# Relative-position attention and a binary-weight feed-forward, added to the input

A Trainium2 kernel in Tile, and a series of changes to it. Each change is traced through the code, then its result is given.

The setup phase normalises `x` twice, projects queries, keys and positions into fp16 high and low halves and values into F32, all stored in DRAM, and runs the binary feed-forward batch by batch in F32R. Attention walks 512 units, each four query rows of every 128-row chunk for all 16 batches of one head, with scores held keys-on-partitions in one of three pairs of PSUM banks `s_t[n % 3]`. For each unit VectorE takes the maximum over the key chunks, TensorE transposes it, VectorE finishes the maximum over keys and negates it, TensorE adds that back into the scores, and ScalarE writes exponentials into `eT`. Sixteen units form a pair entry whose `eT` tile is multiplied by `v_t`, where a column of ones gives the softmax denominator. TensorE, VectorE and ScalarE keep the written order during attention, the framework's tracked dependencies supply the waits, and a last loop divides, projects with `wo_sb` and adds the stored residual.

## The inputs

The reference program's inputs, by name, type and shape:

~~~text
L0_attn_x: float32 [16, 512, 128]
L0_attn_ln_g: float32 [128]
L0_attn_ln_b: float32 [128]
L0_attn_Wq: float32 [128, 128]
L0_attn_bq: float32 [128]
L0_attn_Wk: float32 [128, 128]
L0_attn_bk: float32 [128]
L0_attn_Wv: float32 [128, 128]
L0_attn_bv: float32 [128]
L0_attn_Wp: float32 [128, 128]
L0_attn_Wo: float32 [128, 128]
L0_attn_bo: float32 [128]
L0_attn_u_bias: float32 [16, 8]
L0_attn_v_bias: float32 [16, 8]
L0_ffn_k0: bool [256, 512]
L0_ffn_k1: bool [512, 512]
L0_ffn_k2: bool [512, 128]
L0_ffn_s0: float32 []
L0_ffn_s1: float32 []
L0_ffn_s2: float32 []
~~~

## The kernel

This version passes the check below.

~~~python
import math
from contextlib import ExitStack
import concourse.bass as bass
import concourse.tile as tile
from concourse import mybir
from concourse.masks import make_identity
from concourse._compat import with_exitstack
F32 = mybir.dt.float32
F32R = mybir.dt.float32r
F16 = mybir.dt.float16
U8 = mybir.dt.uint8
I32 = mybir.dt.int32
AF = mybir.ActivationFunctionType
ALU = mybir.AluOpType
AX = mybir.AxisListType
B, S, D, H, DH = 16, 512, 128, 16, 8
P = 128
NC = S // P
DF = 512
NF = DF // P
VW = DH + 1
EPS = 1e-5
ORDERED = {mybir.EngineType.PE, mybir.EngineType.DVE, mybir.EngineType.Activation}
NU = P // 4
UL = 8
NL = NU // UL
UP = NU // 2
NQ = S // 4
LO_OFF, UP_OFF = S - 4, P - 4
WIN = LO_OFF + P
WIND = UP_OFF + P
PAD = P + 1
LN_MAX = 11.5
def attention_order():
    cycles = UP // 2
    last = H * NU // 2
    for c in range(last + 1 + cycles):
        even, odd = 2 * c, 2 * c + 1
        if c < last:
            yield "A", even
            yield "B", even
        if 0 < c <= last:
            yield "T", odd - 2
        if c < last:
            yield "M", even
            yield "A", odd
        if c > cycles:
            yield "V", *divmod(c - 1 - cycles, cycles)
        if c < last:
            yield "T", even
        if 0 < c <= last:
            yield "S", odd - 2
        if c < last:
            yield "B", odd
            yield "M", odd
            yield "S", even
@with_exitstack
def rel_attention_and_binary_ffn(
    ctx: ExitStack,
    tc: tile.TileContext,
    x,
    ln_g,
    ln_b,
    Wq,
    bq,
    Wk,
    bk,
    Wv,
    bv,
    Wp,
    Wo,
    bo,
    u_bias,
    v_bias,
    k0,
    k1,
    k2,
    s0,
    s1,
    s2,
    peT,
    out,
):
    nc = tc.nc
    scale = DH ** -0.5
    const = ctx.enter_context(tc.tile_pool(name="const", bufs=1))
    dram = ctx.enter_context(tc.tile_pool(name="dram", bufs=1, space=bass.MemoryType.DRAM))
    def cst(name, shape, dt=F32):
        return const.tile(shape, dt, tag=name, name=name)
    def scr(name, shape, dt):
        return dram.tile(shape, dt, tag=name, name=name)
    qu_scr = scr("qu_scr", [4, DH * H, B, S], F16)
    qv_scr = scr("qv_scr", [4, DH * H, 5, NL, NC, UL, B], F16)
    k_scr = scr("k_scr", [4, DH * H, B, S], F16)
    p_scr = scr("p_scr", [4, DH * H, 2, WIN + 4], F16)
    pd_scr = scr("pd_scr", [4, DH * H, 2, 2, WIND + 1], F16)
    v_scr = scr("v_scr", [P, H, B, NC * VW], F32)
    rden_scr = scr("rden_scr", [B, H, S], F32)
    sum_scr = scr("sum_scr", [B, H, VW, 2, 2 * P], F32)
    res_scr = [scr(f"res_scr_{b}", [P, NC, D], F32) for b in range(B)]
    Q_PARTS, K_PARTS = ((0, 2), (1, 3)), ((0, 1), (2, 3))
    ident = cst("ident", [P, P])
    ident_r = cst("ident_r", [P, P], F32R)
    wo_sb = cst("wo_sb", [P, D])
    e_scale = cst("e_scale", [P, 1])
    k_t = [cst(f"k_{n}", [P, 4, S], F16) for n in range(2)]
    win = [cst(f"win_{n}", [P, 2, WIN], F16) for n in range(2)]
    win_d = [cst(f"win_d_{n}", [P, 2, WIND], F16) for n in range(2)]
    qc_t = [cst(f"qc_{n}", [P, 4, 4, P], F16) for n in range(2)]
    qp_t = [cst(f"qp_{n}", [P, 2, 4, NC, UL, B], F16) for n in range(2)]
    qd_t = [cst(f"qd_{n}", [P, 2, 2, NC, UL, B], F16) for n in range(2)]
    v_t = [cst(f"v_{n}", [P, B * NC * VW + 32], F32) for n in range(2)]
    with ExitStack() as pre:
        setup = pre.enter_context(tc.tile_pool(name="setup", bufs=1))
        work = pre.enter_context(tc.tile_pool(name="work", bufs=2))
        ps = pre.enter_context(tc.tile_pool(name="ps", bufs=1, space=bass.MemoryType.PSUM))
        def psw(name, tag="w", bufs=3):
            return ps.tile([P, 512], F32, tag=tag, name=name, bufs=bufs)
        def sts(name, shape, dt=F32):
            return setup.tile(shape, dt, tag=name, name=name)
        def load(name, src, shape, dt=F32, eng=nc.sync):
            t = sts(name, shape, dt)
            eng.dma_start(t, src)
            return t
        xn_all = {}
        def load_x(b):
            xn_all[b] = work.tile([P, NC, D], F32, tag="xn", name=f"xn_{b}", bufs=XB)
            nc.sync.dma_start(xn_all[b], x[b].rearrange("(c p) d -> p c d", p=P))
        XB = 6
        for b in range(2):
            load_x(b)
        s_cols = sts("s_cols", [P, 3])
        for n, src in enumerate((s0, s1, s2)):
            nc.scalar.dma_start(s_cols[:, n : n + 1], src.partition_broadcast(P))
        k0_r = load("k0_r", k0.rearrange("(t p) f -> p t f", p=P), [P, 2, DF], U8, nc.scalar)
        k1_r = load("k1_r", k1.rearrange("(t p) f -> p t f", p=P), [P, NF, DF], U8, nc.scalar)
        rows = sts("rows", [6, P])
        for n, src in ((0, bq), (1, bk), (4, ln_g), (5, ln_b)):
            nc.scalar.dma_start(rows[n : n + 1, :], src.rearrange("(o d) -> o d", o=1))
        for n, src in ((2, u_bias), (3, v_bias)):
            nc.scalar.dma_start(rows[n : n + 1, :], src.rearrange("h (o d) -> o h d", o=1))
        wq_sb = load("wq_sb", Wq, [P, D])
        wk_sb = load("wk_sb", Wk, [P, D])
        wp_sb = load("wp_sb", Wp, [P, D])
        bias_bc = sts("bias_bc", [P, 4, D])
        for n, src in enumerate((bq, bk)):
            nc.sync.dma_start(bias_bc[:, n, :], src.partition_broadcast(P))
        for n, src in enumerate((u_bias, v_bias)):
            nc.sync.dma_start(bias_bc[:, n + 2, :], src.rearrange("h d -> (h d)").partition_broadcast(P))
        wv_sb = load("wv_sb", Wv, [P, D])
        bv_sb = load("bv_sb", bv.partition_broadcast(P), [P, D])
        k2_r = load("k2_r", k2.rearrange("(t p) f -> p t f", p=P), [P, NF, D], U8, nc.scalar)
        pe_sb = work.tile([P, S], F32, tag="res", name="pe_sb")
        nc.sync.dma_start(pe_sb, peT)
        bo_sb = load("bo_sb", bo.partition_broadcast(P), [P, D])
        for b in range(2, XB):
            load_x(b)
        nc.sync.dma_start(wo_sb, Wo)
        make_identity(nc, ident)
        st1 = sts("st1", [P, B, NC, 2])
        st2 = sts("st2", [P, B, NC, 2])
        def row_stats(b, src, st):
            for c in range(NC):
                bn = work.tile([P, 6], F32, tag="bn", name=f"bn_{b}_{c}", bufs=4)
                nc.vector.bn_stats(bn, src[:, c, :])
                nc.vector.bn_aggr(st[:, b, c, :], bn)
            var = st[:, b, :, 1]
            v, r, t = (
                work.tile([P, NC], F32, tag=name, name=f"{name}_{b}")
                for name in ("var", "root", "step")
            )
            nc.vector.tensor_scalar(v, var, EPS, None, ALU.add)
            nc.scalar.activation(r, v, AF.Sqrt)
            nc.vector.reciprocal(r, r)
            nc.vector.tensor_tensor(t, v, r, ALU.mult)
            nc.vector.tensor_tensor(t, t, r, ALU.mult)
            nc.vector.tensor_scalar(t, t, -0.5, 1.5, ALU.mult, ALU.add)
            nc.vector.tensor_tensor(var, r, t, ALU.mult)
        def normalize(dst, src, st):
            nc.vector.tensor_scalar(dst, src, st[:, 0:1], st[:, 1:2], ALU.subtract, ALU.mult)
        def norm(b):
            xn = xn_all[b]
            row_stats(b, xn, st1)
            for c in range(NC):
                normalize(xn[:, c, :], xn[:, c, :], st1[:, b, c, :])
        norm(0)
        nc.vector.tensor_copy(ident_r, ident)
        sgn = sts("sgn", [P, 3])
        tmp3 = sts("tmp3", [P, 3])
        nc.vector.tensor_scalar(sgn, s_cols, 0.0, None, ALU.is_gt)
        nc.vector.tensor_scalar(tmp3, s_cols, 0.0, None, ALU.is_lt)
        nc.vector.tensor_tensor(sgn, sgn, tmp3, ALU.subtract)
        nc.vector.tensor_tensor(tmp3, s_cols, sgn, ALU.mult)
        f_c = sts("f_c", [P, 1])
        nc.vector.tensor_tensor(f_c, tmp3[:, 0:1], tmp3[:, 1:2], ALU.mult)
        nc.vector.tensor_tensor(f_c, f_c, s_cols[:, 2:3], ALU.mult)
        nc.vector.tensor_scalar(f_c, f_c, 4.0, None, ALU.mult)
        sg2 = sts("sg2", [P, 2])
        nc.vector.tensor_scalar(sg2, sgn[:, 0:2], 2.0, None, ALU.mult)
        w0_sb = sts("w0_sb", [P, 1, DF], F32R)
        w1_sb = sts("w1_sb", [P, NF, DF], F32R)
        w2_sb = sts("w2_sb", [P, NF, D], F32R)
        kd = work.tile([P, DF], F32, tag="ffo", name="kd")
        nc.vector.tensor_tensor(kd, k0_r[:, 0, :], k0_r[:, 1, :], ALU.subtract)
        nc.vector.tensor_scalar(w0_sb[:, 0, :], kd, sg2[:, 0:1], None, ALU.mult)
        for t in range(NF):
            nc.vector.tensor_scalar(
                w1_sb[:, t, :], k1_r[:, t, :], sg2[:, 1:2], sgn[:, 1:2], ALU.mult, ALU.subtract
            )
        wq_d, wk_d, wp_d = (sts(name, [P, D]) for name in ("wq_d", "wk_d", "wp_d"))
        rows_d = sts("rows_d", [6, P])
        nc.vector.tensor_copy(rows_d, rows)
        def by_feature(t):
            return t.rearrange("p (h d) -> p d h", d=DH)
        def of_feature(t):
            return t.rearrange("p (d h) -> p d h", h=H)
        for dst, src in ((rows_d[:4], rows[:4]), (wq_d, wq_sb), (wk_d, wk_sb), (wp_d, wp_sb)):
            nc.vector.tensor_copy(of_feature(dst), by_feature(src))
        cols = sts("cols", [P, 6])
        pt = psw("ptr_rows")
        nc.tensor.transpose(pt[:, :6], rows_d, ident[:6, :6])
        nc.vector.tensor_copy(cols, pt[:, :6])
        g_c, b_c = cols[:, 4:5], cols[:, 5:6]
        ab = work.tile([P, 2 * D], F32, tag="x2", name="ab")
        t_abs = sts("t_abs", [P, 3])
        w_abs = sts("w_abs", [P, 3, D])
        for dst, src in (
            (t_abs[:, 0:2], cols[:, 4:6]),
            (w_abs[:, 0, :], wq_sb),
            (w_abs[:, 1, :], wk_sb),
            (w_abs[:, 2, :], wp_sb),
            (bias_bc, bias_bc),
        ):
            nc.scalar.activation(dst, src, AF.Abs)
        nc.vector.tensor_scalar(t_abs[:, 2:3], t_abs[:, 0:1], LN_MAX, None, ALU.mult)
        nc.vector.tensor_tensor(t_abs[:, 2:3], t_abs[:, 2:3], t_abs[:, 1:2], ALU.add)
        nc.vector.memset(ab[:, D:], 1.0)
        nc.vector.tensor_scalar(ab[:, :D], ab[:, D:], t_abs[:, 2:3], None, ALU.mult)
        pb = psw("bounds")
        nc.tensor.matmul(
            pb[:, : 2 * D], lhsT=ab[:, :D], rhs=w_abs[:, 0:2, :], start=True, stop=True
        )
        nc.tensor.matmul(pb[:, 2 * D : 3 * D], lhsT=ab[:, D:], rhs=w_abs[:, 2, :], start=True, stop=True)
        bnd = w_abs
        nc.vector.tensor_copy(bnd, pb[:, : 3 * D].rearrange("p (n d) -> p n d", n=3))
        nc.vector.tensor_tensor(bnd[:, 0:2, :], bnd[:, 0:2, :], bias_bc[:, 0:2, :], ALU.add)
        for n in range(2):
            nc.vector.tensor_tensor(bnd[:, 0, :], bnd[:, 0, :], bias_bc[:, 2 + n, :], ALU.add)
        bmax = sts("bmax", [P, 2])
        nc.vector.tensor_reduce(bmax[:, 0:1], bnd[:, 0, :], AX.X, ALU.max)
        nc.vector.tensor_reduce(bmax[:, 1:2], bnd[:, 1:3, :], AX.XY, ALU.max)
        nc.vector.tensor_scalar(bmax, bmax, 2.0 ** -30, 2.0 ** 60, ALU.max, ALU.min)
        nc.vector.tensor_scalar(
            bmax.bitcast(I32), bmax.bitcast(I32), 0x7F800000, None, ALU.bitwise_and
        )
        pw = sts("pw", [P, 2])
        nc.vector.reciprocal(pw, bmax)
        nc.vector.tensor_scalar(pw, pw, 2.0 ** 13, None, ALU.mult)
        k_mul = pw[:, 1:2]
        q_mul = sts("q_mul", [P, 1])
        nc.vector.tensor_scalar(q_mul, pw[:, 0:1], scale, None, ALU.mult)
        nc.vector.tensor_tensor(e_scale, bmax[:, 0:1], bmax[:, 1:2], ALU.mult)
        nc.vector.tensor_scalar(e_scale, e_scale, 2.0 ** -26, None, ALU.mult)
        b_cols = sts("b_cols", [P, 3])
        nc.vector.tensor_tensor(b_cols[:, 0:1], cols[:, 0:1], cols[:, 2:3], ALU.add)
        nc.vector.tensor_tensor(b_cols[:, 1:2], cols[:, 0:1], cols[:, 3:4], ALU.add)
        nc.vector.tensor_scalar(b_cols[:, 0:2], b_cols[:, 0:2], q_mul, None, ALU.mult)
        nc.vector.tensor_tensor(b_cols[:, 2:3], cols[:, 1:2], k_mul, ALU.mult)
        nc.vector.tensor_scalar(w2_sb, k2_r, 2.0, -1.0, ALU.mult, ALU.add)
        def positions():
            pp = psw("pp")
            nc.tensor.matmul(pp, lhsT=wp_d, rhs=pe_sb, start=True, stop=True)
            p32 = work.tile([P, S], F32, tag="t32", name="p32", bufs=3)
            nc.scalar.activation(p32, pp, AF.Identity, scale=k_mul)
            halves_to(p32, *[t[:, PAD : PAD + S] for t in p_half])
        def windows():
            for n in range(2):
                for part in K_PARTS[n]:
                    for side, x0, d0 in ((0, PAD, PAD + S - P + 2), (1, 0, PAD - P + 1)):
                        nc.sync.dma_start(p_scr[part, :, side], p_half[n][:, x0 : x0 + WIN + 4])
                        for t in range(2):
                            nc.sync.dma_start(
                                pd_scr[part, :, side, t], p_half[n][:, d0 - 2 * t : d0 - 2 * t + WIND + 1]
                            )
        p_half = [sts(f"p_half_{n}", [P, PAD + S + PAD], F16) for n in range(2)]
        qv_all = [sts(f"qv_{n}", [P, 4, NQ, B], F16) for n in range(2)]
        v_b = [sts(f"v_b_{n}", [P, H, NC, VW]) for n in range(2)]
        for t in v_b:
            nc.gpsimd.memset(t, 1.0)
        for n in range(2):
            for t in (p_half[n], qc_t[n], qp_t[n], qd_t[n], v_t[n]):
                nc.gpsimd.memset(t, 0.0)
        x2T = {}
        pq_of = {}
        def halves_to(src, hi, lo):
            nc.scalar.copy(hi, src)
            nc.gpsimd.tensor_tensor(lo, src, hi, ALU.subtract)
        def norm2(b):
            row_stats(b, xn_all[b], st2)
            x2 = work.tile([P, NC, D], F32, tag="x2", name=f"x2_{b}")
            for c in range(NC):
                normalize(x2[:, c, :], xn_all[b][:, c, :], st2[:, b, c, :])
            x2T[b] = x2
        def transposed2(b):
            x2 = x2T[b]
            x2T[b] = work.tile([P, S], F32, tag="x2T", name=f"x2T_{b}")
            pt = psw(f"pt2_{b}")
            for c in range(NC):
                nc.tensor.transpose(pt[:, c * P : (c + 1) * P], x2[:, c, :], ident)
            nc.scalar.activation(x2T[b], pt, AF.Identity, bias=b_c, scale=g_c)
        def scaled(b, n, src):
            mul = k_mul if n == 2 else q_mul
            t = work.tile([P, S], F32, tag="t32", name=f"t32_{b}_{n}", bufs=3)
            dst = t
            if n < 2:
                src = src.rearrange("p (a l m) -> p l a m", a=NC, l=NL)
                dst = t.rearrange("p (l a m) -> p l a m", l=NL, a=NC)
            nc.scalar.activation(dst, src, AF.Identity, bias=b_cols[:, n : n + 1], scale=mul)
            return t
        def stored(b, t, dst, parts):
            hv = [work.tile([P, S], F16, tag=f"hv{m}", name=f"hv{m}_{b}", bufs=3) for m in range(2)]
            halves_to(t, *hv)
            for m in range(2):
                for part in parts[m]:
                    nc.sync.dma_start(dst[part, :, b, :], hv[m])
        def project_q(b):
            pq = psw(f"pq_{b}")
            nc.tensor.matmul(pq, lhsT=wq_d, rhs=x2T[b], start=True, stop=True)
            tu, tv = scaled(b, 0, pq), scaled(b, 1, pq)
            stored(b, tu, qu_scr, Q_PARTS)
            halves_to(tv.rearrange("p (q r) -> p r q", r=4), *[q[:, :, :, b] for q in qv_all])
        def project_k(b):
            pk = psw(f"pk_{b}")
            nc.tensor.matmul(pk, lhsT=wk_d, rhs=x2T[b], start=True, stop=True)
            stored(b, scaled(b, 2, pk), k_scr, K_PARTS)
        def project_v(b):
            pv = psw(f"pv_{b}")
            for c in range(NC):
                nc.tensor.matmul(
                    pv[:, c * D : (c + 1) * D],
                    lhsT=x2T[b][:, c * P : (c + 1) * P],
                    rhs=wv_sb,
                    start=True,
                    stop=True,
                )
            vb = v_b[b % 2]
            nc.vector.tensor_tensor(
                vb[:, :, :, :DH].rearrange("p h c d -> p c h d"),
                pv.rearrange("p (c h d) -> p c h d", c=NC, d=DH),
                bv_sb.rearrange("p (h d) -> p h d", d=DH).unsqueeze(1).to_broadcast([P, NC, H, DH]),
                ALU.add,
            )
            nc.sync.dma_start(v_scr[:, :, b, :], vb.rearrange("p h c w -> p h (c w)"))
        def relaid():
            for n in range(2):
                after = work.tile([P, NL * NC, UL, B], F16, tag="after", name=f"after_{n}", bufs=1)
                first = qv_all[n][:, 0].rearrange("p (x u) b -> p x u b", u=UL)
                end = NL * NC - NC
                nc.scalar.copy(after[:, :, : UL - 1], first[:, :, 1:])
                nc.scalar.copy(after[:, :end, UL - 1], first[:, NC:, 0])
                nc.scalar.copy(after[:, end : end + NC - 1, UL - 1], first[:, 1:NC, 0])
                nc.vector.memset(after[:, end + NC - 1, UL - 1], 0.0)
                for part in Q_PARTS[n]:
                    dst = qv_scr[part].rearrange("f r l a u b -> f r (l a u b)")
                    nc.sync.dma_start(dst[:, :4], qv_all[n].rearrange("p r q b -> p r (q b)"))
                    nc.sync.dma_start(dst[:, 4], after.rearrange("p x u b -> p (x u b)"))
        acts = {}
        def split(src, name, tag, bufs, relu=False):
            hi = work.tile([P, S], F32R, tag=f"{tag}h", name=f"hi_{name}", bufs=bufs)
            lo = work.tile([P, S], F32R, tag=f"{tag}l", name=f"lo_{name}", bufs=bufs)
            if relu:
                nc.scalar.activation(hi, src, AF.Relu)
                nc.vector.scalar_tensor_tensor(lo, src, 0.0, hi, ALU.max, ALU.subtract)
            else:
                nc.scalar.copy(hi, src)
                nc.vector.tensor_tensor(lo, src, hi, ALU.subtract)
            return hi, lo
        def ffn_in(b):
            pt = psw(f"ptn_{b}", "f", 5)
            for c in range(NC):
                nc.tensor.transpose(pt[:, c * P : (c + 1) * P], xn_all[b][:, c, :], ident)
            acts[b, 0] = [split(pt, f"x_{b}", "x", 2)]
            if b + XB < B:
                load_x(b + XB)
        def ffn_layer(b, layer, f):
            w = (w0_sb, w1_sb, w2_sb)[layer]
            h = acts[b, layer]
            ph = psw(f"ph{layer}_{b}_{f}", "f", 5)
            n = len(h)
            for m in range(2):
                for t in range(n):
                    nc.tensor.matmul(
                        ph,
                        lhsT=w[:, t, f * P : (f + 1) * P],
                        rhs=h[t][m],
                        start=(m == 0 and t == 0),
                        stop=(m == 1 and t == n - 1),
                    )
            if layer < 2:
                part = split(ph, f"{layer}_{b}_{f}", f"h{layer}", 5 - layer, relu=True)
                acts.setdefault((b, layer + 1), []).append(part)
            else:
                o = work.tile([P, S], F32, tag="ffo", name=f"ffo_{b}")
                nc.scalar.activation(o, ph, AF.Copy, scale=f_c)
                acts[b, 3] = o
                res = work.tile([P, NC, D], F32, tag="res", name=f"res_{b}")
                nc.sync.dma_start(res, x[b].rearrange("(c p) d -> p c d", p=P))
                nc.gpsimd.tensor_tensor(res, res, bo_sb.unsqueeze(1).to_broadcast([P, NC, D]), ALU.add)
                acts[b, 4] = res
        def ffn_out(b):
            o, res = acts[b, 3], acts[b, 4]
            pt = psw(f"pto_{b}", "f", 5)
            for c in range(NC):
                nc.tensor.transpose(pt[:, c * P : (c + 1) * P], o[:, c * P : (c + 1) * P], ident)
            nc.vector.tensor_tensor(res, pt.rearrange("p (c d) -> p c d", c=NC), res, ALU.add)
            nc.sync.dma_start(res_scr[b], res)
        queue = [lambda: norm2(0), lambda: norm(1), lambda: transposed2(0), positions]
        for b in range(B):
            if b + 1 < B:
                queue.append(lambda b=b: norm2(b + 1))
            queue.append(lambda b=b: project_q(b))
            if b + 2 < B:
                queue.append(lambda b=b: norm(b + 2))
            queue.append(lambda b=b: project_k(b))
            if b + 1 < B:
                queue.append(lambda b=b: transposed2(b + 1))
            queue.append(lambda b=b: project_v(b))
        queue.extend((relaid, windows))
        rate, due = len(queue) / (12 * 5), 0.0
        def more():
            nonlocal due
            due += rate
            while due >= 1 and queue:
                queue.pop(0)()
                due -= 1
        ffn_in(0)
        for f in range(NF):
            ffn_layer(0, 0, f)
            queue.pop(0)()
        for b in range(B):
            if b + 1 < B:
                ffn_in(b + 1)
            for f in range(NF):
                ffn_layer(b, 1, f)
                more()
            if b > 0:
                ffn_out(b - 1)
            if b + 1 < B:
                for f in range(NF):
                    ffn_layer(b + 1, 0, f)
            more()
            ffn_layer(b, 2, 0)
        ffn_out(B - 1)
    big_end = ExitStack()
    big = big_end.enter_context(tc.tile_pool(name="big", bufs=1))
    wk = big_end.enter_context(tc.tile_pool(name="wk", bufs=2))
    def load_head(h):
        m = h % 2
        src = p_scr.rearrange("t (d h) s j -> (t d) h s j", h=H)[:, h]
        src_d = pd_scr.rearrange("t (d h) s n j -> (t d) h s n j", h=H)[:, h]
        for n in range(4):
            rows_n = slice(32 * n, 32 * n + 32)
            nc.sync.dma_start(
                k_t[m][rows_n], k_scr.rearrange("t (d h) b j -> (t d) h b j", h=H)[:, h, n::4, :]
            )
            nc.sync.dma_start(win[m][rows_n], src[:, :, 3 - n : 3 - n + WIN])
            r, side = n // 2, n % 2
            nc.sync.dma_start(win_d[m][rows_n], src_d[:, side, :, 1 - r : 1 - r + WIND])
        nc.sync.dma_start(v_t[m][:, : B * NC * VW], v_scr[:, h].rearrange("p b f -> p (b f)"))
    def load_queries(h, l):
        m = l % 2
        qv = qv_scr.rearrange("t (d h) r l a u b -> (t d) h r l (a u b)", h=H)[:, h, :, l]
        qu = qu_scr.rearrange("t (d h) b i -> (t d) h b i", h=H)[:, h]
        for n in range(4):
            rows_n = slice(32 * n, 32 * n + 32)
            nc.sync.dma_start(qc_t[m][rows_n, :, n, :], qu[:, n::4, l * P : (l + 1) * P])
            nc.sync.dma_start(
                qp_t[m][rows_n, :, n].rearrange("p s a u b -> p s (a u b)"), qv[:, n : n + 2]
            )
            r, side = n // 2, n % 2
            nc.sync.dma_start(
                qd_t[m][rows_n, :, r].rearrange("p t a u b -> p t (a u b)"),
                qv[:, r + side : r + side + 3 : 2],
            )
    with ExitStack() as att:
        att.enter_context(tc.manual_schedule(engines=ORDERED))
        ps_s = att.enter_context(tc.tile_pool(name="ps_s", bufs=1, space=bass.MemoryType.PSUM))
        ps_t = att.enter_context(tc.tile_pool(name="ps_t", bufs=1, space=bass.MemoryType.PSUM))
        ps_a = att.enter_context(tc.tile_pool(name="ps_a", bufs=1, space=bass.MemoryType.PSUM))
        s_t = [
            [ps_s.tile([P, 2, NC, B, 4], F32, tag=f"s_{n}_{m}", name=f"s_{n}_{m}") for m in range(2)]
            for n in range(3)
        ]
        def scores(n, half, st):
            h, u = st["h"], st["u"]
            sp = st["ps"][half]
            blocks = sp.rearrange("p c a b r -> p (c a) b r")
            kt = k_t[h % 2]
            m = (u // UL) % 2
            qc = qc_t[m].rearrange("p g b (a i) -> p g b a i", a=NC)
            qp, qd = qp_t[m], qd_t[m]
            ul = u % UL
            for c in (2 * half, 2 * half + 1):
                for g in range(4):
                    nc.tensor.matmul(
                        sp[:, c % 2, :, 4 * g : 4 * g + 4, :].rearrange("p a b r -> p b a r"),
                        lhsT=kt[:, g, c * P : (c + 1) * P],
                        rhs=qc[:, g, :, :, 4 * ul : 4 * ul + 4],
                        start=(c % 2 == 0 and g == 0),
                        stop=False,
                        skip_group_check=True,
                    )
            for side, off, dist in ((0, LO_OFF, range(-1, -NC, -1)), (1, UP_OFF, range(1, NC))):
                for d in dist:
                    cs = [c for c in (2 * half, 2 * half + 1) if 0 <= c - d < NC]
                    if not cs:
                        continue
                    x0 = (cs[0] % 2) * NC + cs[0] - d
                    y0 = off + d * P - 4 * u
                    nc.tensor.matmul(
                        blocks[:, x0 : x0 + (NC + 1) * (len(cs) - 1) + 1 : NC + 1].rearrange(
                            "p x b r -> p x r b"
                        ),
                        lhsT=win[h % 2][:, side, y0 : y0 + P],
                        rhs=qp[:, side, :, cs[0] - d : cs[-1] - d + 1, ul, :].rearrange(
                            "p r a b -> p a r b"
                        ),
                        start=False,
                        stop=False,
                        skip_group_check=True,
                    )
            for t in range(2):
                x0 = 2 * half
                nc.tensor.matmul(
                    blocks[:, x0 : x0 + NC + 2 : NC + 1, :, 2 * t : 2 * t + 2].rearrange(
                        "p x b r -> p x r b"
                    ),
                    lhsT=win_d[h % 2][:, t, UP_OFF - 4 * u : WIND - 4 * u],
                    rhs=qd[:, t, :, 2 * half : 2 * half + 2, ul, :].rearrange("p r a b -> p a r b"),
                    start=False,
                    stop=False,
                    skip_group_check=True,
                )
        def flat(t):
            return t.rearrange("p c a b r -> p c (a b r)")
        def max_first(n, st):
            st["m"] = wk.tile([P, 2 * P], F32R, tag="m", name=f"m_{n}", bufs=3)
            nc.vector.tensor_reduce(
                st["m"], flat(st["ps"][0]).rearrange("p c x -> p x c"), AX.X, ALU.max
            )
        def max_second(n, st):
            for c in range(2):
                nc.vector.tensor_tensor(st["m"], flat(st["ps"][1])[:, c], st["m"], ALU.max)
        def max_over_rows(n, st):
            pt = ps_t.tile([P, 2, P], F32R, tag="t", name=f"pm_{n}")
            for f in range(2):
                nc.tensor.transpose(pt[:, f, :], st["m"][:, f * P : (f + 1) * P], ident_r)
            nm = wk.tile([P, 2], F32R, tag="nm", name=f"nm_{n}")
            nc.vector.tensor_reduce(nm, pt, AX.X, ALU.max, negate=True)
            st["nm"] = nm
        def shift(n, st):
            for half in range(2):
                for f in range(2):
                    nc.tensor.matmul(
                        flat(st["ps"][half])[:, :, f * P : (f + 1) * P],
                        lhsT=st["nm"][:, f : f + 1].to_broadcast([P, P]),
                        rhs=ident_r.unsqueeze(1).to_broadcast([P, 2, P]),
                        start=False,
                        stop=(f == 1),
                        skip_group_check=True,
                    )
        def exponentials(n, st):
            i0 = 4 * (st["u"] % UP)
            for half in range(2):
                cs = slice(2 * half, 2 * half + 2)
                nc.scalar.activation(
                    st["eT"][:, cs, :, :, i0 : i0 + 4].rearrange("p c a b r -> p (c a b) r"),
                    st["ps"][half].rearrange("p c a b r -> p (c a b) r"),
                    AF.Exp,
                    scale=e_scale,
                )
        def weighted(pair, k):
            h = pair["h"]
            g, c = k // NC, k % NC
            if g % 2 == 0 and c == 0:
                pair["pa"] = ps_a.tile([P, 2, 2 * P], F32, tag="a", name=f"pa_{pair['n']}_{g}")
            for r in range(4):
                b = 4 * g + r
                v0 = (b * NC + c) * VW
                nc.tensor.matmul(
                    pair["pa"][32 * r : 32 * r + 32, g % 2],
                    lhsT=v_t[h % 2][:, v0 : v0 + 32],
                    rhs=pair["eT"][:, c, :, b, :],
                    start=(g % 2 == 0 and c == 0),
                    stop=(g % 2 == 1 and c == NC - 1),
                    skip_group_check=True,
                )
        def stored_sums(pair, half):
            h, up = pair["h"], pair["up"]
            av = wk.tile([P, 2, 2 * P], F32, tag="av", name=f"av_{pair['n']}_{half}")
            nc.scalar.copy(av, pair["pa"])
            for r in range(4):
                nc.sync.dma_start(
                    sum_scr[8 * half + r : 8 * half + 8 : 4, h, :, up, :].rearrange("g w i -> w g i"),
                    av[32 * r : 32 * r + VW],
                )
        def inverted_sums(h, half):
            bs = slice(8 * half, 8 * half + 8)
            t = wk.tile([P, S // 16], F32, tag="den", name=f"den_{h}_{half}", bufs=4)
            nc.sync.dma_start(
                t, sum_scr[bs, h, DH].rearrange("b u i -> b (u i)").rearrange("b (q m) -> b q m", q=16)
            )
            def rest():
                nc.vector.reciprocal(t, t)
                nc.sync.dma_start(rden_scr[bs, h].rearrange("b (q m) -> b q m", q=16), t)
            return rest
        loads = [(h, l) for h in range(H) for l in range(NL)]
        load_head(0)
        load_queries(0, 0)
        load_queries(0, 1)
        units, pairs, later = {}, {}, []
        for op, n, *k in attention_order():
            if op == "A":
                h, u = n // NU, n % NU
                if u % UP == 0:
                    pairs[n // UP] = {
                        "n": n // UP,
                        "h": h,
                        "up": u // UP,
                        "eT": big.tile([P, NC, NC, B, 64], F32, tag="eT", name=f"eT_{n}", bufs=2),
                    }
                units[n] = {"h": h, "u": u, "eT": pairs[n // UP]["eT"], "ps": s_t[n % 3]}
                scores(n, 0, units[n])
                max_first(n, units[n])
                nl = n // UL + 1
                if u % UL == 1 and 2 <= nl < len(loads):
                    if nl % NL == 0:
                        load_head(nl // NL)
                    load_queries(*loads[nl])
            elif op == "B":
                scores(n, 1, units[n])
            elif op == "M":
                max_second(n, units[n])
            elif op == "T":
                max_over_rows(n, units[n])
            elif op == "S":
                shift(n, units[n])
                exponentials(n, units.pop(n))
            else:
                for m in range(2):
                    weighted(pairs[n], 2 * k[0] + m)
                if k[0] % 4 == 1 and later:
                    later.pop(0)()
                if k[0] % 4 == 3:
                    stored_sums(pairs[n], k[0] // 4)
                    if n % 2 == 1:
                        later.append(inverted_sums(pairs[n]["h"], k[0] // 4))
        for rest in later:
            rest()
    big_end.close()
    with tc.tile_pool(name="ps_o", bufs=4, space=bass.MemoryType.PSUM) as ps_o:
        last = ctx.enter_context(tc.tile_pool(name="last", bufs=6))
        for b in range(B):
            raw, rden, hT, res = (
                last.tile([P, S], F32, tag=name, name=f"{name}_{b}")
                for name in ("raw", "rden", "hT", "res")
            )
            nc.sync.dma_start(raw, sum_scr[b, :, :DH].rearrange("h w u i -> h w (u i)"))
            nc.scalar.dma_start(rden, rden_scr[b].unsqueeze(1).to_broadcast([H, DH, S]))
            nc.sync.dma_start(res, res_scr[b].rearrange("p c d -> p (c d)"))
            eng = nc.vector if b % 2 else nc.gpsimd
            eng.tensor_tensor(
                hT.rearrange("p (a u i) -> p a u i", a=NC, u=2),
                raw.rearrange("p (u a i) -> p a u i", u=2, a=NC),
                rden.rearrange("p (u a i) -> p a u i", u=2, a=NC),
                ALU.mult,
            )
            po = ps_o.tile([P, S], F32, tag="po", name=f"po_{b}")
            for c in range(NC):
                cs = slice(c * P, (c + 1) * P)
                nc.tensor.matmul(po[:, cs], lhsT=hT[:, cs], rhs=wo_sb, start=True, stop=True)
            nc.vector.tensor_tensor(res, po, res, ALU.add)
            nc.sync.dma_start(
                out[b].rearrange("(c p) d -> p c d", p=P), res.rearrange("p (c d) -> p c d", c=NC)
            )
_NAMES = [
    "L0_attn_x", "L0_attn_ln_g", "L0_attn_ln_b", "L0_attn_Wq", "L0_attn_bq", "L0_attn_Wk",
    "L0_attn_bk", "L0_attn_Wv", "L0_attn_bv", "L0_attn_Wp", "L0_attn_Wo", "L0_attn_bo",
    "L0_attn_u_bias", "L0_attn_v_bias", "L0_ffn_k0", "L0_ffn_k1", "L0_ffn_k2", "L0_ffn_s0",
    "L0_ffn_s1", "L0_ffn_s2",
]
def _encoding():
    import numpy as np
    div = np.exp(np.arange(0, D, 2, dtype=np.float32) * np.float32(-math.log(10000.0) / D))
    ang = (np.arange(S, dtype=np.float32)[:, None] * div.astype(np.float32)).astype(np.float64)
    pe = np.stack([np.sin(ang), np.cos(ang)], axis=-1).reshape(S, D)
    return np.ascontiguousarray(pe.T.astype(np.float32))
def kernel(**inputs):
    import numpy as _np
    import concourse.bacc as _bacc
    import concourse.tile as _tile
    from concourse import mybir as _mybir
    from concourse.bass_utils import run_bass_kernel_spmd as _run
    nc = _bacc.Bacc("TRN2", target_bir_lowering=False, num_devices=1)
    arrays, args = {}, []
    def give(name, a):
        arrays[name] = a
        args.append(nc.dram_tensor(name, a.shape, _mybir.dt.from_np(a.dtype), kind="ExternalInput").ap())
    for name in _NAMES:
        a = _np.ascontiguousarray(inputs[name])
        give(f"in_{name}_dram", a)
    give("const_peT_dram", _encoding())
    args.append(nc.dram_tensor("out_0_dram", (B, S, D), F32, kind="ExternalOutput").ap())
    with _tile.TileContext(nc) as tc:
        rel_attention_and_binary_ffn(tc, *args)
    r = _run(nc, [arrays], core_ids=[0])
    return r.results[0]["out_0_dram"]
~~~

## The check

Each version is built for the chip and then run in the instruction-level simulator with its race detector on. The run must end, and the outputs must be finite and agree with the reference within bounds. A version can fail by a data race (a PSUM bank conflict among them), a semaphore race, a deadlock, NaN or inf, wrong values, a read of memory that it has not written, or a refusal by the build. The simulator fills memory that was never written with NaN and refuses most reads of bytes that still belong to an earlier tile. Tile gives a tile its slot at its first write; tiles of one tag take their slots in the order in which the code first writes them, while other ready work may be reordered; a deadlock over slots is found when the kernel is built.

## Change 1, to the kernel above

~~~diff
--- before.py
+++ after.py
@@ -8,6 +8,7 @@
 F32 = mybir.dt.float32
 F32R = mybir.dt.float32r
 F16 = mybir.dt.float16
+BF16 = mybir.dt.bfloat16
 U8 = mybir.dt.uint8
 I32 = mybir.dt.int32
 AF = mybir.ActivationFunctionType
@@ -30,30 +31,20 @@
 WIN = LO_OFF + P
 WIND = UP_OFF + P
 PAD = P + 1
+STEPS = "A0 G1- H1- F0 B0 A1 G0 T1- N1- H0 F1 V X1- T0 N0 Y1- B1 X0 Y0"
 LN_MAX = 11.5
 def attention_order():
     cycles = UP // 2
     last = H * NU // 2
     for c in range(last + 1 + cycles):
-        even, odd = 2 * c, 2 * c + 1
-        if c < last:
-            yield "A", even
-            yield "B", even
-        if 0 < c <= last:
-            yield "T", odd - 2
-        if c < last:
-            yield "M", even
-            yield "A", odd
-        if c > cycles:
-            yield "V", *divmod(c - 1 - cycles, cycles)
-        if c < last:
-            yield "T", even
-        if 0 < c <= last:
-            yield "S", odd - 2
-        if c < last:
-            yield "B", odd
-            yield "M", odd
-            yield "S", even
+        for step in STEPS.split():
+            if step == "V":
+                if c > cycles:
+                    yield "V", *divmod(c - 1 - cycles, cycles)
+                continue
+            late = step.endswith("-")
+            if late <= c < last + late:
+                yield step[0], 2 * (c - late) + int(step[1])
 @with_exitstack
 def rel_attention_and_binary_ffn(
     ctx: ExitStack,
@@ -100,7 +91,7 @@
     res_scr = [scr(f"res_scr_{b}", [P, NC, D], F32) for b in range(B)]
     Q_PARTS, K_PARTS = ((0, 2), (1, 3)), ((0, 1), (2, 3))
     ident = cst("ident", [P, P])
-    ident_r = cst("ident_r", [P, P], F32R)
+    ident_b = cst("ident_b", [P, P], BF16)
     wo_sb = cst("wo_sb", [P, D])
     e_scale = cst("e_scale", [P, 1])
     k_t = [cst(f"k_{n}", [P, 4, S], F16) for n in range(2)]
@@ -184,7 +175,7 @@
             for c in range(NC):
                 normalize(xn[:, c, :], xn[:, c, :], st1[:, b, c, :])
         norm(0)
-        nc.vector.tensor_copy(ident_r, ident)
+        nc.vector.tensor_copy(ident_b, ident)
         sgn = sts("sgn", [P, 3])
         tmp3 = sts("tmp3", [P, 3])
         nc.vector.tensor_scalar(sgn, s_cols, 0.0, None, ALU.is_gt)
@@ -548,37 +539,33 @@
             nc.vector.tensor_reduce(
                 st["m"], flat(st["ps"][0]).rearrange("p c x -> p x c"), AX.X, ALU.max
             )
-        def max_second(n, st):
-            for c in range(2):
-                nc.vector.tensor_tensor(st["m"], flat(st["ps"][1])[:, c], st["m"], ALU.max)
+        def max_second(n, st, c):
+            nc.vector.tensor_tensor(st["m"], flat(st["ps"][1])[:, c], st["m"], ALU.max)
+        def transposed(n, st):
+            st["pt"] = ps_t.tile([P, 2, P], BF16, tag="t", name=f"pm_{n}")
+            for f in range(2):
+                nc.tensor.transpose(st["pt"][:, f, :], st["m"][:, f * P : (f + 1) * P], ident_b)
         def max_over_rows(n, st):
-            pt = ps_t.tile([P, 2, P], F32R, tag="t", name=f"pm_{n}")
+            st["nm"] = wk.tile([P, 2], BF16, tag="nm", name=f"nm_{n}")
+            nc.vector.tensor_reduce(st["nm"], st["pt"], AX.X, ALU.max, negate=True)
+        def exponentials(n, st, half):
             for f in range(2):
-                nc.tensor.transpose(pt[:, f, :], st["m"][:, f * P : (f + 1) * P], ident_r)
-            nm = wk.tile([P, 2], F32R, tag="nm", name=f"nm_{n}")
-            nc.vector.tensor_reduce(nm, pt, AX.X, ALU.max, negate=True)
-            st["nm"] = nm
-        def shift(n, st):
-            for half in range(2):
-                for f in range(2):
-                    nc.tensor.matmul(
-                        flat(st["ps"][half])[:, :, f * P : (f + 1) * P],
-                        lhsT=st["nm"][:, f : f + 1].to_broadcast([P, P]),
-                        rhs=ident_r.unsqueeze(1).to_broadcast([P, 2, P]),
-                        start=False,
-                        stop=(f == 1),
-                        skip_group_check=True,
-                    )
-        def exponentials(n, st):
+                nc.tensor.matmul(
+                    flat(st["ps"][half])[:, :, f * P : (f + 1) * P],
+                    lhsT=st["nm"][:, f : f + 1].to_broadcast([P, P]),
+                    rhs=ident_b.unsqueeze(1).to_broadcast([P, 2, P]),
+                    start=False,
+                    stop=(f == 1),
+                    skip_group_check=True,
+                )
             i0 = 4 * (st["u"] % UP)
-            for half in range(2):
-                cs = slice(2 * half, 2 * half + 2)
-                nc.scalar.activation(
-                    st["eT"][:, cs, :, :, i0 : i0 + 4].rearrange("p c a b r -> p (c a b) r"),
-                    st["ps"][half].rearrange("p c a b r -> p (c a b) r"),
-                    AF.Exp,
-                    scale=e_scale,
-                )
+            cs = slice(2 * half, 2 * half + 2)
+            nc.scalar.activation(
+                st["eT"][:, cs, :, :, i0 : i0 + 4].rearrange("p c a b r -> p (c a b) r"),
+                st["ps"][half].rearrange("p c a b r -> p (c a b) r"),
+                AF.Exp,
+                scale=e_scale,
+            )
         def weighted(pair, k):
             h = pair["h"]
             g, c = k // NC, k % NC
@@ -631,7 +618,6 @@
                     }
                 units[n] = {"h": h, "u": u, "eT": pairs[n // UP]["eT"], "ps": s_t[n % 3]}
                 scores(n, 0, units[n])
-                max_first(n, units[n])
                 nl = n // UL + 1
                 if u % UL == 1 and 2 <= nl < len(loads):
                     if nl % NL == 0:
@@ -639,13 +625,18 @@
                     load_queries(*loads[nl])
             elif op == "B":
                 scores(n, 1, units[n])
-            elif op == "M":
-                max_second(n, units[n])
+            elif op == "F":
+                max_first(n, units[n])
+            elif op in "GH":
+                max_second(n, units[n], "GH".index(op))
             elif op == "T":
+                transposed(n, units[n])
+            elif op == "N":
                 max_over_rows(n, units[n])
-            elif op == "S":
-                shift(n, units[n])
-                exponentials(n, units.pop(n))
+            elif op == "X":
+                exponentials(n, units[n], 0)
+            elif op == "Y":
+                exponentials(n, units.pop(n), 1)
             else:
                 for m in range(2):
                     weighted(pairs[n], 2 * k[0] + m)
~~~

The change drives attention from a `STEPS` string, splits the max, transpose and exponential work into smaller functions, and makes `ident_b`, `pt` and `nm` BF16 while `m` stays F32R. Two things are to be checked: whether the operand and output dtypes of the `nc.tensor.transpose` in `transposed` are a legal combination, and whether each `s_t` buffer is reused only after its previous unit's `exponentials`.

`max_first` allocates `st["m"]` as `wk.tile([P, 2 * P], F32R, ...)`, and `transposed` hands it to `nc.tensor.transpose` with `ident_b`, a BF16 tile. The Trainium skill's TensorE page describes a transpose as the matmul `in.T @ identity`, so the 4-byte `m` is stationary and the 2-byte identity moves. A matmul with a float32 or float32r operand needs the other operand in the same dtype. Earlier matmuls pair F32 with F32, F32R with F32R, or F16 with F16. In cycle 0 the steps marked `-` are skipped, so `T0` reaches the first mixed pair, at unit 0 and `f` = 0.

The same call has a second fault: the PSUM page says a transpose writes its input dtype uncast, and `pt` is BF16. The operand pair is refused while the instruction is being built, before any output exists.

Unit 2c takes `s_t` from unit 2c-3, whose `Y1-` lies in cycle c-1; unit 2c+1 takes it from unit 2c-2, whose `Y0` ends cycle c-1. That reuse is ordered, yet the build stops at the first call of `transposed`.

Verdict: the build refuses it.

Result: the version was refused by the build.

~~~text
AssertionError: matmul: lhsT has dtype dt.float32r and rhs dt.bfloat16; when either input is float32 or float32r both must have the same dtype (the compiler back end fails NEFF generation with NCC_IBIR034 "Mixing of 32-bit and non-32-bit Matmult inputs not supported"); tensor_copy one operand into a tile of the other's dtype
  line 706, in kernel: rel_attention_and_binary_ffn(tc, *args)
  line 633, in rel_attention_and_binary_ffn: transposed(n, units[n])
  line 547, in transposed: nc.tensor.transpose(st["pt"][:, f, :], st["m"][:, f * P : (f + 1) * P], ident_b)
~~~

## Change 2, to the kernel above

~~~diff
--- before.py
+++ after.py
@@ -8,6 +8,7 @@
 F32 = mybir.dt.float32
 F32R = mybir.dt.float32r
 F16 = mybir.dt.float16
+BF16 = mybir.dt.bfloat16
 U8 = mybir.dt.uint8
 I32 = mybir.dt.int32
 AF = mybir.ActivationFunctionType
@@ -30,30 +31,20 @@
 WIN = LO_OFF + P
 WIND = UP_OFF + P
 PAD = P + 1
+STEPS = "A0 G1- H1- F0 B0 A1 G0 T1- N1- H0 F1 V X1- T0 N0 Y1- B1 X0 Y0"
 LN_MAX = 11.5
 def attention_order():
     cycles = UP // 2
     last = H * NU // 2
     for c in range(last + 1 + cycles):
-        even, odd = 2 * c, 2 * c + 1
-        if c < last:
-            yield "A", even
-            yield "B", even
-        if 0 < c <= last:
-            yield "T", odd - 2
-        if c < last:
-            yield "M", even
-            yield "A", odd
-        if c > cycles:
-            yield "V", *divmod(c - 1 - cycles, cycles)
-        if c < last:
-            yield "T", even
-        if 0 < c <= last:
-            yield "S", odd - 2
-        if c < last:
-            yield "B", odd
-            yield "M", odd
-            yield "S", even
+        for step in STEPS.split():
+            if step == "V":
+                if c > cycles:
+                    yield "V", *divmod(c - 1 - cycles, cycles)
+                continue
+            late = step.endswith("-")
+            if late <= c < last + late:
+                yield step[0], 2 * (c - late) + int(step[1])
 @with_exitstack
 def rel_attention_and_binary_ffn(
     ctx: ExitStack,
@@ -100,7 +91,7 @@
     res_scr = [scr(f"res_scr_{b}", [P, NC, D], F32) for b in range(B)]
     Q_PARTS, K_PARTS = ((0, 2), (1, 3)), ((0, 1), (2, 3))
     ident = cst("ident", [P, P])
-    ident_r = cst("ident_r", [P, P], F32R)
+    ident_b = cst("ident_b", [P, P], BF16)
     wo_sb = cst("wo_sb", [P, D])
     e_scale = cst("e_scale", [P, 1])
     k_t = [cst(f"k_{n}", [P, 4, S], F16) for n in range(2)]
@@ -184,7 +175,7 @@
             for c in range(NC):
                 normalize(xn[:, c, :], xn[:, c, :], st1[:, b, c, :])
         norm(0)
-        nc.vector.tensor_copy(ident_r, ident)
+        nc.vector.tensor_copy(ident_b, ident)
         sgn = sts("sgn", [P, 3])
         tmp3 = sts("tmp3", [P, 3])
         nc.vector.tensor_scalar(sgn, s_cols, 0.0, None, ALU.is_gt)
@@ -544,41 +535,37 @@
         def flat(t):
             return t.rearrange("p c a b r -> p c (a b r)")
         def max_first(n, st):
-            st["m"] = wk.tile([P, 2 * P], F32R, tag="m", name=f"m_{n}", bufs=3)
+            st["m"] = wk.tile([P, 2 * P], BF16, tag="m", name=f"m_{n}", bufs=3)
             nc.vector.tensor_reduce(
                 st["m"], flat(st["ps"][0]).rearrange("p c x -> p x c"), AX.X, ALU.max
             )
-        def max_second(n, st):
-            for c in range(2):
-                nc.vector.tensor_tensor(st["m"], flat(st["ps"][1])[:, c], st["m"], ALU.max)
+        def max_second(n, st, c):
+            nc.vector.tensor_tensor(st["m"], flat(st["ps"][1])[:, c], st["m"], ALU.max)
+        def transposed(n, st):
+            st["pt"] = ps_t.tile([P, 2, P], BF16, tag="t", name=f"pm_{n}")
+            for f in range(2):
+                nc.tensor.transpose(st["pt"][:, f, :], st["m"][:, f * P : (f + 1) * P], ident_b)
         def max_over_rows(n, st):
-            pt = ps_t.tile([P, 2, P], F32R, tag="t", name=f"pm_{n}")
+            st["nm"] = wk.tile([P, 2], BF16, tag="nm", name=f"nm_{n}")
+            nc.vector.tensor_reduce(st["nm"], st["pt"], AX.X, ALU.max, negate=True)
+        def exponentials(n, st, half):
             for f in range(2):
-                nc.tensor.transpose(pt[:, f, :], st["m"][:, f * P : (f + 1) * P], ident_r)
-            nm = wk.tile([P, 2], F32R, tag="nm", name=f"nm_{n}")
-            nc.vector.tensor_reduce(nm, pt, AX.X, ALU.max, negate=True)
-            st["nm"] = nm
-        def shift(n, st):
-            for half in range(2):
-                for f in range(2):
-                    nc.tensor.matmul(
-                        flat(st["ps"][half])[:, :, f * P : (f + 1) * P],
-                        lhsT=st["nm"][:, f : f + 1].to_broadcast([P, P]),
-                        rhs=ident_r.unsqueeze(1).to_broadcast([P, 2, P]),
-                        start=False,
-                        stop=(f == 1),
-                        skip_group_check=True,
-                    )
-        def exponentials(n, st):
+                nc.tensor.matmul(
+                    flat(st["ps"][half])[:, :, f * P : (f + 1) * P],
+                    lhsT=st["nm"][:, f : f + 1].to_broadcast([P, P]),
+                    rhs=ident_b.unsqueeze(1).to_broadcast([P, 2, P]),
+                    start=False,
+                    stop=(f == 1),
+                    skip_group_check=True,
+                )
             i0 = 4 * (st["u"] % UP)
-            for half in range(2):
-                cs = slice(2 * half, 2 * half + 2)
-                nc.scalar.activation(
-                    st["eT"][:, cs, :, :, i0 : i0 + 4].rearrange("p c a b r -> p (c a b) r"),
-                    st["ps"][half].rearrange("p c a b r -> p (c a b) r"),
-                    AF.Exp,
-                    scale=e_scale,
-                )
+            cs = slice(2 * half, 2 * half + 2)
+            nc.scalar.activation(
+                st["eT"][:, cs, :, :, i0 : i0 + 4].rearrange("p c a b r -> p (c a b) r"),
+                st["ps"][half].rearrange("p c a b r -> p (c a b) r"),
+                AF.Exp,
+                scale=e_scale,
+            )
         def weighted(pair, k):
             h = pair["h"]
             g, c = k // NC, k % NC
@@ -631,7 +618,6 @@
                     }
                 units[n] = {"h": h, "u": u, "eT": pairs[n // UP]["eT"], "ps": s_t[n % 3]}
                 scores(n, 0, units[n])
-                max_first(n, units[n])
                 nl = n // UL + 1
                 if u % UL == 1 and 2 <= nl < len(loads):
                     if nl % NL == 0:
@@ -639,13 +625,18 @@
                     load_queries(*loads[nl])
             elif op == "B":
                 scores(n, 1, units[n])
-            elif op == "M":
-                max_second(n, units[n])
+            elif op == "F":
+                max_first(n, units[n])
+            elif op in "GH":
+                max_second(n, units[n], "GH".index(op))
             elif op == "T":
+                transposed(n, units[n])
+            elif op == "N":
                 max_over_rows(n, units[n])
-            elif op == "S":
-                shift(n, units[n])
-                exponentials(n, units.pop(n))
+            elif op == "X":
+                exponentials(n, units[n], 0)
+            elif op == "Y":
+                exponentials(n, units.pop(n), 1)
             else:
                 for m in range(2):
                     weighted(pairs[n], 2 * k[0] + m)
~~~

The change drives attention from a `STEPS` string, splits the max, transpose and exponential work into smaller functions, and carries `m`, `pt`, `nm` and the identity in BF16. Two things are to be checked: whether a row maximum rounded to BF16 still shifts every score of a row equally and safely, and whether `STEPS` finishes every use of `s_t`, `pt` and `eT` before its reuse.

`max_first` rounds the maximum into BF16 `m`; a value already in BF16 survives `max_second`, `transposed` and the negation unchanged, so each query's maximum is rounded once. Both transpose operands and `pt` are BF16, and the two 128-element runs start at bytes 0 and 256, the aligned even runs that the Trainium skill's PSUM page asks of 2-byte transposes. `exponentials` multiplies `nm` by exact ones and adds one number to all 512 keys of a query. The ones column of `v_b` sums the same exponentials, so the common factor cancels. An error of at most 1/128 of the maximum leaves fp32's exponent range only past a logit near 11,000.

Unit 2c reuses `s_t` from unit 2c-3, finished by `Y1-` in cycle c-1; unit 2c+1 reuses it from unit 2c-2, finished by `Y0` there. The single `pt` slot alternates `T1- N1-`, then `T0 N0`. For the two `eT` slots, pair k is last read by `V` of cycle 8k+16, and pair k+2 is first written by that cycle's later `X0`. Every wait points backward in the written order, so no circle forms.

Verdict: it passes the check.

Result: the version passed the check.

## Change 3, on top of change 2

~~~diff
--- before.py
+++ after.py
@@ -618,6 +618,7 @@
                     }
                 units[n] = {"h": h, "u": u, "eT": pairs[n // UP]["eT"], "ps": s_t[n % 3]}
                 scores(n, 0, units[n])
+                max_first(n, units[n])
                 nl = n // UL + 1
                 if u % UL == 1 and 2 <= nl < len(loads):
                     if nl % NL == 0:
~~~

The change calls `max_first` in the `A` step as well, so each unit computes its first-half maximum there and again at `F`, into a new `m` tile each time. Two things are to be checked: whether the three slots of tag `m` can serve both tiles per unit without a circular wait, and whether `max_second` and `transposed` use an `m` holding the complete first-half maximum.

Each cycle c below `last` now first-writes four tiles of tag `m`: at `A0`, `F0`, `A1` and `F1`. The tile from an `A` step is written by one reduce and read by nothing, because `F` rebinds `st["m"]`; its slot is free when that reduce ends. At `A1` the tiles still needed are unit 2c-1's, until `T1-`, and unit 2c's, until `T0`, so two of three slots are held and the third serves the new tile. Even if the slot wanted were unit 2c-1's, `T1-` follows the scores of `A1` on TensorE and needs only `H1-` and the previous `N0`, both ahead of this reduce on VectorE. No circle closes.

`scores(n, 0, ...)` fills chunks 0 and 1 before either reduce reads `ps[0]`. That bank is next changed by the unit's own `X` step, after its `F`, so both reduces see the same scores. `F0` precedes `G0`, `H0` and `T0`; `F1` precedes the next cycle's `G1-`, `H1-` and `T1-`. All of them use the tile from `F`, which holds the full first-half maximum.

Verdict: it passes the check.

Result: the version passed the check.
